# A change to a kernel

A Trainium2 kernel in raw Bass. Each change is traced through the code before it is run; then its result is given, and at the end why.

## The inputs

From the reference program:

~~~python
kernel_name = 'mk_decoder_preln_d2_seqx_r4_3b2358'
~~~

The reference program's inputs, by name, type and shape:

~~~text
x: float32 [16, 112, 512]
ctx_2048: float32 [16, 375, 512]
mask_BxSx4224_bf0: bool [16, 112, 1056]
L0_attn_weight_qkv: float32 [768, 512]
L0_attn_weight_proj: float32 [512, 512]
L0_xattn_ln_w: float32 [512]
L0_xattn_ln_b: float32 [512]
L0_xattn_wq: float32 [2048, 512]
L0_xattn_wq_scale: float32 []
L0_xattn_q_in_scale: float32 [512]
L0_xattn_wqx: float32 [2048, 512]
L0_xattn_wqx_scale: float32 []
L0_xattn_qx_in_scale: float32 [512]
L0_xattn_wk: float32 [1024, 512]
L0_xattn_wk_scale: float32 []
L0_xattn_k_in_scale: float32 [512]
L0_xattn_wv: float32 [1024, 512]
L0_xattn_wv_scale: float32 []
L0_xattn_v_in_scale: float32 [512]
L0_xattn_w_kv_x: float32 [2048, 512]
L0_xattn_qln_w: float32 [128]
L0_xattn_qln_b: float32 [128]
L0_xattn_kln_w: float32 [128]
L0_xattn_kln_b: float32 [128]
L0_xattn_qxln_w: float32 [128]
L0_xattn_qxln_b: float32 [128]
L0_xattn_kxln_w: float32 [128]
L0_xattn_kxln_b: float32 [128]
L0_xattn_wproj: float32 [512, 4096]
L0_xattn_proj_w_scale: float32 []
L0_xattn_proj_in_scale: float32 []
L0_xattn_proj_smooth: float32 [4096]
L0_ffn_gate_w: float32 [512, 8]
L0_ffn_w1: float32 [8, 512, 448]
L0_ffn_w2: float32 [8, 448, 512]
L0_ffn_w3: float32 [8, 512, 448]
L0_ffn_sw1: float32 [512, 448]
L0_ffn_sw2: float32 [448, 512]
L0_ffn_sw3: float32 [512, 448]
L0_ffn_expert_bias: float32 [8]
L1_attn_Wq: float32 [512, 512]
L1_attn_bq: float32 [512]
L1_attn_Wk: float32 [512, 512]
L1_attn_bk: float32 [512]
L1_attn_Wv: float32 [512, 512]
L1_attn_bv: float32 [512]
L1_attn_Wo: float32 [512, 512]
L1_attn_bo: float32 [512]
L1_xattn_wq: float32 [512, 512]
L1_xattn_wk: float32 [512, 512]
L1_xattn_wv: float32 [512, 512]
L1_xattn_wo: float32 [512, 512]
L1_ffn_W_up: float32 [2048, 512]
L1_ffn_W_gate: float32 [2048, 512]
L1_ffn_W_down: float32 [512, 2048]
~~~

## The kernel

This version passes the check below. Parts that the changes do not touch are left out, as marked.

~~~python
from contextlib import ExitStack
import concourse.bass as bass
from concourse import mybir
from concourse.alu_op_type import AluOpType as ALU
F32 = mybir.dt.float32
F32R = mybir.dt.float32r
BF16 = mybir.dt.bfloat16
U16 = mybir.dt.uint16
I32 = mybir.dt.int32
ACT = mybir.ActivationFunctionType
AX = mybir.AxisListType
P = 128
B = 16
S = 112
# ... lines 15 to 23 left out
def product(pe, out, lhs, rhs, first, last):
    pairs = [(lhs[0], rhs[0])]
    if len(lhs) > 1:
        pairs.append((lhs[1], rhs[0]))
    if len(rhs) > 1:
        pairs.append((lhs[0], rhs[1]))
    for n, (a, b) in enumerate(pairs):
        mm = pe.matmul(out, a, b, start=first and n == 0, stop=last and n == len(pairs) - 1)
    return mm
# ... lines 33 to 51 left out
        self.banks = ctx.enter_context(nc.psum_tensor("bank", [P, 8, 512], F32))
        self.ps = [self.banks[:, i, :] for i in range(8)]
        self.ident = self.sb(ctx, "ident", [P, P], F32)
        self.half = self.sb(ctx, "minus_half", [P, 32], F32)
# ... lines 56 to 77 left out
def constants(k):
    nc = k.nc
    zeroed = k.sem("const_zeroed")
    with nc.Block() as block:
        @block.gpsimd
        def _(pool):
# ... lines 84 to 87 left out
            pool.affine_select(out=k.ident[:], in_=k.ident[:], compare_op=ALU.not_equal, fill=1.0,
                               base=0, pattern=[[-1, P]], channel_multiplier=1).then_inc(zeroed, 1)
            pool.wait_ge(zeroed, 4)
def grouped_attention(k, x, following, raw, zT, mask, yrow, ahead):
    nc, ps = k.nc, k.ps
# ... lines 93 to 102 left out
    with ExitStack() as ctx:
# ... lines 104 to 115 left out
        stats = sb("next_stats", [T, 2, 6])
# ... lines 117 to 127 left out
        def unit_bank(n):
            return 6 + n % 2 if n < 10 else (6, 4)[n % 2]
# ... lines 130 to 134 left out
        def _(pe):
# ... lines 136 to 141 left out
            def project_unit(n):
                g, part, m = n // 8, (wq, wk)[n % 8 // 4], n % 4
# ... lines 144 to 158 left out
            def scores(t):
                pe.wait_ge(s["unit_taken"], 8 * (t // GROUP + 1))
                wait(pe, s["scores_masked"], 4 * t)
                for c in range(4):
                    for r in range(4):
                        rows = slice(32 * r, 32 * r + 32)
# ... lines 165 to 179 left out
            def weigh_values(t):
                pe.wait_ge(s["probsT_ready"], 4 * t + 4)
                pe.wait_ge(s["v_taken"], min(t + GROUP, B))
                for c in range(4):
                    for r in range(4):
                        h = 4 * c + r
                        mm = pe.matmul(tiled(7)[32 * r:32 * r + 32, c, :], v[:, t % GROUP, 32 * h:32 * h + 32],
                                       probT[:, r, c, :], start=True, stop=True)
                mm.then_inc(s["outT_in_psum"], 1)
            def project_out(t):
                pe.wait_ge(s["out_low"], t + 2)
                pe.wait_ge(s["unit_taken"], min(2 * t + 11, 32))
                wait(pe, s["x_done"], t)
# ... lines 193 to 212 left out
            for t in range(B):
# ... lines 214 to 217 left out
                if 11 + 2 * t < 32:
                    wait(pe, s["x_done"], t)
# ... lines 220 to 231 left out
        def _(act):
# ... lines 233 to 238 left out
            def take_unit(n):
                act.wait_ge(s["unit_in_psum"], n + 1)
                g, m = n // 8, n % 4
                out, col, by = ((qT, m, scale), (kT, DC + m, 1.0))[n % 8 // 4]
# ... lines 243 to 300 left out
        def _(dve):
            def normalise(b):
                wait(dve, s["zT_in_psum"], b - 1)
                if b >= READY:
                    dve.wait_ge(s["first_rooted"], 1 if b < 8 else 2 if b < LATE else 3)
                dve.tensor_scalar(z[:, b % 2], x[:, b, :], k.mean_var[0:T, b, 0:1], k.rstd[0:T, b:b + 1],
                                  ALU.subtract, ALU.mult).then_inc(s["z_ready"], 1)
            def weight_low(c, turn):
                n = following_number(c)
                dve.wait_ge(s["w_high"], turn)
                dve.tensor_tensor(following.raw_low[:, n % RAW, :], raw[:, n % RAW, :],
                                  flat(following.high_of(n)).bitcast(F32), ALU.subtract).then_inc(s["w_low"], 1)
            def measure_first(a, e):
                for b in range(a, e):
                    dve.bn_stats(first_stats[:, b, :], x[:, b, :]).then_inc(s["first_stat"], 1)
# ... lines 316 to 328 left out
            def z_low(b):
                dve.wait_ge(s["z_high"], b + 1)
                high = zT[0][:, b // GROUP % 2, :, of_batch(b)]
                dve.tensor_tensor(zT[1][:, b // GROUP % 2, :, of_batch(b)], tiled(z_bank(b)), high.bitcast(F32),
                                  ALU.subtract).then_inc(s["z_low"], 1)
            def tops(t):
                dve.wait_ge(s["scores_in_psum"], t + 1)
                wait(dve, s["probsT_in_psum"], 4 * (t - 1))
                for r in range(4):
                    dve.tensor_tensor(prob[:, t % 2, r], tiled(r)[0:T], mask[:, None, :].to_broadcast([T, 4, T]),
                                      ALU.add).then_inc(s["scores_masked"], 1)
# ... lines 340 to 346 left out
            def out_low(t):
                dve.wait_ge(s["out_high"], t + 2)
                dve.tensor_tensor(oT[1][:], tiled(7), oT[0][:].bitcast(F32), ALU.subtract).then_inc(s["out_low"], 1)
            def add_out(t):
                dve.wait_ge(s["y_in_psum"], t + 2)
                dve.wait_ge(s["x_biased"], t + 1)
                dve.tensor_tensor(x[:, t, :], ps[6][0:T, :], x[:, t, :], ALU.add).then_inc(s["x_done"], 1)
            def measure_next(t):
                dve.wait_ge(s["x_done"], t + 1)
                dve.bn_stats(stats[:, t % 2], x[:, t, :]).then_inc(s["next_stat"], 1)
                dve.wait_ge(s["next_stat"], t + 1)
                dve.bn_aggr(k.mean_var[0:T, t, :], stats[:, t % 2]).then_inc(s["next_centre"], 1)
                dve.wait_ge(s["next_centre"], t + 1)
                dve.tensor_scalar(ve[:, t:t + 1], k.mean_var[0:T, t, 1:2], EPS, None, ALU.add).then_inc(s["next_vareps"], 1)
            dve.tensor_scalar(bias_cols[:, 0:DC], bias_cols[:, 0:DC], scale, None, ALU.mult).then_inc(s["cols_scaled"], 1)
# ... lines 362 to 368 left out
            dve.tensor_tensor(oT[1][:], bias_cols[:, 2 * DC:3 * DC, None].to_broadcast([P, DC, T]),
                              oT[0][:].bitcast(F32), ALU.subtract).then_inc(s["out_low"], 1)
# ... lines 371 to 387 left out
            dve.tensor_tensor(bias_o[:], ps[6][0:T, :], bias_o[:], ALU.add).then_inc(s["bias_ready"], 1)
# ... lines 389 to 402 left out
        def _(pool):
            def divide(t):
                for r in range(4):
                    pool.wait_ge(s["inverse_ready"], 2 * t + r // 2 + 1)
                    pool.tensor_tensor(prob[:, t % 2, r], prob[:, t % 2, r],
                                       inverse[:, r, :, None].to_broadcast([T, 4, T]), ALU.mult).then_inc(s["probs_ready"], 1)
            def add_bias(t):
                pool.wait_ge(s["z_ready"], t + 1)
                pool.tensor_tensor(x[:, t, :], x[:, t, :], bias_o[:], ALU.add).then_inc(s["x_biased"], 1)
# ... lines 412 to 435 left out
        def _(sp):
            for i, place, rows, to in late_pieces():
                sp.dma_start(prob[to, 1].rearrange("p r c t -> p (r c t)")[:, i * D:(i + 1) * D], yrow[rows, place, :]).then_inc(s["late_landed"], 16)
# ... lines 439 to 449 left out
KEYS = 375
HALF_HEADS = 8
FP8_MAX = 448.0
NT = S * B // P
QS, KS, VS, OS = (range(DC * i, DC * i + DC) for i in range(4))
# ... lines 455 to 467 left out
class HalfWeights:
# ... lines 469 to 475 left out
        self.scaled = [piece for piece in self.by_pool if self.scale_of(*piece) is not None]
# ... lines 477 to 493 left out
    def round_high(self, act, half, which):
        for i in which:
            raw, out, scale = piece_of(*self.raw, i), piece_of(*self.high, i), self.scale_of(half, i)
            act.wait_ge(self.k.weight_landed[i], 16 * (half + 1))
            if (half, i) in self.scaled:
                act.wait_ge(self.k.piece_scaled, self.scaled.index((half, i)) + 1)
                scale = None
            act.activation(out, raw, ACT.Copy, scale=1.0 if scale is None else scale).then_inc(self.k.piece_high, 1)
    def low_by_pool(self, pool, half, which):
        for i in which:
            pool.wait_ge(self.k.piece_high, self.every.index((half, i)) + 1)
            pool.tensor_tensor(piece_of(*self.low, i), piece_of(*self.raw, i), piece_of(*self.high, i).bitcast(F32),
                               ALU.subtract).then_inc(self.k.piece_low_pool, 1)
    def low_by_dve(self, dve, half, which):
        for i in which:
            scale = self.scale_of(half, i)
            dve.wait_ge(self.k.piece_high, self.every.index((half, i)) + 1)
            dve.scalar_tensor_tensor(out=piece_of(*self.low, i), in0=piece_of(*self.raw, i),
                                     scalar=1.0 if scale is None else scale, in1=piece_of(*self.high, i).bitcast(F32),
                                     op0=ALU.mult, op1=ALU.subtract).then_inc(self.k.piece_low_dve, 1)
# ... lines 514 to 519 left out
def normed_attention(k, name, x, x1, inputs, io, phase, weights, arriving, products_of):
    nc, ps = k.nc, k.ps
    raw_scale, in_inverse, in_affine, smooth_inverse, proj_scale, head_ln = products_of
    own = phase == "self"
# ... lines 524 to 529 left out
    wo_parts = [w_ for w_ in (wo[:], wo_low[:])]
    STEPS = 2 * B
    KT, KN = (1, S) if own else (3, KEYS // 3)
    NK = KT * KN
    H, GR = HALF_HEADS, HALF_HEADS // 2
# ... lines 535 to 538 left out
    U = 2 + 2 * KT
    LU = 2 + KT
    UNIT_BANK = [0, 1, 4, 0] if own else [n % 2 for n in range(U)]
# ... lines 542 to 545 left out
    Y_BANK = 5 if own else 6
    NV = 3 if own else 1
# ... lines 548 to 553 left out
    with ExitStack() as ctx:
        def sb(n, shape, dt=F32):
            return k.sb(ctx, f"{name}_{n}", shape, dt)
        xq = sb("xq", [P, NV, DC, S], F32R)
        if not own:
            ctx_part = [sb(f"ctx_part{i}", [P, DC, NK], F32R) for i in range(2)]
        stats = sb("stats", [P, LU, 4, 6])
        mv = sb("mv", [P, LU, 4, 2])
        ve = sb("ve", [P, LU, 4])
        rstd = sb("rstd", [P, LU, 4])
        qn = sb("qn", [S, H, P])
        kn = sb("kn", [KN, KT, GR, P])
        v = sb("v", [KN, KT, GR * P])
        qT = sb("qT", [P, H, S])
        kT = sb("kT", [P, GR, NK])
        carry = sb("carry", [1, 1])
        neg_max = sb("neg_max", [S, H])
        total = sb("total", [S, H])
        inverse = sb("inverse", [S, H])
        prob = sb("prob", [S, SLOTS, HS, NK])
        probT_rows = sb("probT", [P, 2, KT, 4 if own else 2, S])
        probT = probT_rows[0:KN]
        scaled = sb("scaled", [P, H, S])
        clipped = probT_rows[:, 0].rearrange("p j a t -> p (j a t)").bitcast(BF16).rearrange("p (h t) -> p h t", t=S) \
# ... lines 578 to 583 stand in the diff
            step(1, True)
            with eng.Fori(2, B - 2) as g:
                step(g, True)
            for g in range(B - 2, B + 2):
                step(g, True)
            apart = STEPS - 2 if own else STEPS - 1
            with eng.Fori(B + 2, apart) as g:
                step(g, True, B)
            for g in range(apart, STEPS):
                step(g, g < STEPS - 1, B)
        def sequence(g, base=0):
            return g % B if isinstance(g, int) else g - base
        def fixed(g):
# ... lines 597 to 604 stand in the diff
            return ps[2 + t % 3]
        def probs_bank(t):
            if own:
                return ps[5] if t == 0 else ps[2]
            return ps[4] if t == NS - 1 else ps[5]
        def probsT_of(pair, j):
            if own:
                return probT[:, pair // 2, 0, 2 * (pair % 2):2 * (pair % 2) + 2, :].rearrange("p a t -> p (a t)")
            return probT[:, pair % 2, j, :, :].rearrange("p a t -> p (a t)")
        @block.sync
        def _(sp):
            pieces = [weight_pieces(io, half) for half in range(HALVES)]
            def load(g, base=0):
                wait(sp, s["xq_ready"], g)
                sp.dma_start(xq_raw[:], inputs[:, bass.ds(sequence(g, base), 1)].rearrange("p b t n -> p (b t n)"))\
                    .then_inc(k.xq_landed, 16)
                wait(sp, s["ctx_low"], g)
                sp.dma_start(ctx_raw[:], io["ctxT"][bass.ds(sequence(g, base), 1)]
                             .rearrange("b p (c n) -> p (b c) n", c=DC)).then_inc(k.ctx_landed, 16)
            def replace(half, last):
                for which, unit in ((QS, 2), (KS, LU), (VS, U)):
                    sp.wait_ge(s["unit_in_psum"], U * last + unit)
                    weights.load(sp, pieces[half], which)
            def replace_out(half, last):
                sp.wait_ge(s["y_in_psum"], last + 1)
                weights.load(sp, pieces[half], OS)
            if own:
# ... lines 632 to 639 left out
                sp.wait_ge(s["xq_ready"], STEPS)
                sp.wait_ge(s["xv_ready"], STEPS)
# ... lines 642 to 660 left out
        def _(pool):
            def root(b, n):
                rows = unit_rows(n)
                pool.wait_ge(s["centre"], 4 * (LU * b + n + 1))
                pool.tensor_tensor(ve[0:rows, n, :], mv[0:rows, n, :, 1], k.eps[0:rows, 0:4], ALU.add)\
                    .then_inc(s["vareps"], 1)
                pool.wait_ge(s["vareps"], LU * b + n + 1)
                pool.tensor_tensor(rstd[0:rows, n, :], ve[0:rows, n, :], k.half[0:rows, 0:4], ALU.pow)\
                    .then_inc(s["rooted"], 1)
            def round_cat(b):
                pool.wait_ge(s["cat_magic"], b + 1)
                pool.tensor_tensor(scaled[:], clipped, magic[:], ALU.add).then_inc(s["cat_shifted"], 1)
                pool.wait_ge(s["cat_shifted"], b + 1)
                pool.tensor_tensor(catq[:], scaled[:], magic[:], ALU.subtract).then_inc(s["cat_rounded"], 1)
            def step(g, one_more, base=0):
                at = g % B if isinstance(g, int) else None
                half = half_of(g, base)
                for n in range(LU if one_more else 0):
                    if not own and fixed(g) == B - 1 and n in (0, 3):
                        weights.low_by_pool(pool, half + 1, KS if n == 0 else VS)
# ... lines 681 to 687 stand in the diff
                root(0, n)
            over_loop(pool, step)
# ... lines 690 to 696 stand in the diff
                if opening and n == 2:
                    weights.wait_low(pe, half_of(b), KS)
                if opening and n == LU:
                    weights.wait_low(pe, half_of(b), VS)
                if n == 2 and not own:
                    pe.wait_ge(s["ctx_low"], b + 1)
                if n == LU and own:
                    pe.wait_ge(s["xv_ready"], b + 1)
                last = max((m for m in range(n) if UNIT_BANK[m] == UNIT_BANK[n]), default=None)
# ... lines 706 to 712 stand in the diff
                for c in range(DC):
                    if opening and n == 0:
                        weights.wait_low(pe, half_of(b), QS[c:c + 1])
                    if n < 2:
                        lhs, rhs = [xq[:, 0, c, :]], [h[:, c, n * 512:(n + 1) * 512] for h in wq]
                    else:
                        key = n < LU
                        j = (n - 2) % KT
                        rhs = [h[:, c, 0:512] for h in (wk if key else wv)]
                        lhs = [xq[:, 1 if key else 2, c, :]] if own else \
                            [h[:, c, j * KN:(j + 1) * KN] for h in ctx_part]
                    mm = product(pe, bank, lhs, rhs, c == 0, c == DC - 1)
                mm.then_inc(s["unit_in_psum"], 1)
            def turn(b):
                for g in range(2):
                    pe.wait_ge(s["normed"], LU * b + g + 1)
                    if not own:
                        wait(pe, s["cat_scaled"], 2 * b)
                    for h in range(4):
                        mm = pe.transpose(ps[TBANK[g]][:, h * S:(h + 1) * S], qn[:, 4 * g + h, :], k.ident[0:S, 0:S])
                    mm.then_inc(s["turned_in_psum"], 1)
                pe.wait_ge(s["normed"], LU * b + LU)
                for n, groups in enumerate(KG):
                    for i, g in enumerate(groups):
                        for j in range(KT):
                            at = (i * KT + j) * KN
# ... lines 739 to 749 stand in the diff
                if t == 0:
                    pe.wait_ge(s["turned_ready"], TG * b + TG)
                if t >= 3:
                    pe.wait_ge(s["exp_done"], NS * b + t - 2)
                for i in range(HS):
# ... lines 755 to 758 left out
            def turn_probs(b, t):
                pe.wait_ge(s["probs_ready"], NS * b + t + 1)
                if own:
                    if t == 0:
                        wait(pe, s["x_done"], b - 1)
                else:
                    wait(pe, s["probsT_ready"], NS * b + min(t, NS - 2))
                for i in range(HS):
                    for j in range(KT):
                        at = (i * KT + j) * S
# ... lines 769 to 771 left out
            def weigh_values(b, pair):
                if pair == 0:
                    pe.wait_ge(s["v_ready"], KT * (b + 1))
                    if own:
                        wait(pe, s["cat_scaled"], 2 * b)
                    else:
                        wait(pe, s["x_done"], b)
                pe.wait_ge(s["probsT_ready"], NS * b + (2 * pair + 1) // HS + 1)
                at = (pair % 2) * 2 * S
                for j in range(KT):
                    mm = pe.matmul(ps[6 + pair // 2][:, at:at + 2 * S], v[:, j, pair * P:(pair + 1) * P],
                                   probsT_of(pair, j), start=j == 0, stop=j == KT - 1)
                if pair % 2:
                    mm.then_inc(s["cat_in_psum"], 1)
            def step(b, one_more, base=0):
                first = isinstance(b, int) and b == 0
                if own:
                    turn(b)
                    unit(b, LU)
                    scores(b, 0)
                    scores(b, 1)
                    if one_more:
                        unit(b + 1, 0)
                        unit(b + 1, 1)
                    turn_probs(b, 0)
# ... lines 797 to 807 stand in the diff
                        weigh_values(b - 1, GR - 1)
                    unit(b, LU + 1)
                    turn(b)
                    unit(b, LU + 2)
                    scores(b, 0)
                    scores(b, 1)
                    if not first:
                        project_out(b - 1)
                    for t in range(NS):
# ... lines 817 to 821 left out
                        if t >= 3 and t % 2 == 1:
                            weigh_values(b, (t - 3) // 2)
            for n in range(LU):
# ... lines 825 to 830 left out
        def _(act):
            def cast(b, base=0):
                if not own:
                    act.wait_ge(k.xq_landed, 16 * b + 16)
                wait(act, s["unit_in_psum"], U * (b - 1) + LU)
                if own:
                    source = inputs[:, 0:2, bass.ds(sequence(b, base), 1)].rearrange("p v b c t -> p v (b c t)")
                    act.activation(xq[:, 0:NQ].rearrange("p v c t -> p v (c t)"), source, ACT.Copy).then_inc(s["xq_ready"], 1)
                else:
                    act.activation(xq[:, 0].rearrange("p c (t s) -> p t c s", s=8),
                                   xq_raw[:].rearrange("p (t c s) -> p t c s", c=DC, s=8), ACT.Copy)\
                        .then_inc(s["xq_ready"], 1)
            def cast_for_values(b, base=0):
                wait(act, s["unit_in_psum"], U * b)
                act.activation(xq[:, 2].rearrange("p c t -> p (c t)"),
                               inputs[:, 2, bass.ds(sequence(b, base), 1)].rearrange("p b c t -> p (b c t)"), ACT.Copy)\
                    .then_inc(s["xv_ready"], 1)
            def split_ctx(b):
                act.wait_ge(k.ctx_landed, 16 * b + 16)
                wait(act, s["unit_in_psum"], U * b)
                act.activation(ctx_part[0][:], ctx_raw[:], ACT.Copy).then_inc(s["ctx_high"], 1)
            def take_values(b, j):
# ... lines 853 to 859 stand in the diff
                    if n < 2:
                        out = qT[:, 4 * n:4 * n + 4, :].rearrange("p h t -> p (h t)")
                        at = ln_q
                    else:
                        out = kT[:, KG[n - 2][0]:KG[n - 2][-1] + 1, :].rearrange("p g t -> p (g t)")
                        at = ln_k
                    act.activation(out, ps[TBANK[n]][:, 0:out.shape[1]], ACT.Identity, scale=head_ln[:, at:at + 1],
                                   bias=head_ln[:, at + 1:at + 2]).then_inc(s["turned_ready"], 1)
            def exponential(b, t):
# ... lines 869 to 871 left out
                for i in range(HS):
                    h = HS * t + i
                    op = act.activation(prob[:, t % SLOTS, i, :], score_bank(t)[0:S, i * NK:(i + 1) * NK], ACT.Exp,
                                        bias=neg_max[:, h:h + 1], accum_out=total[:, h:h + 1])
                op.then_inc(s["exp_done"], 1)
            def take_probsT(b, t):
                act.wait_ge(s["probsT_in_psum"], NS * b + t + 1)
                if own:
                    wait(act, s["cat_shifted"], b)
# ... lines 881 to 885 left out
            def step(b, one_more, base=0):
                at = b % B if isinstance(b, int) else None
# ... lines 888 to 907 left out
                if one_more:
                    if own:
                        cast_for_values(b + 1, base)
                    else:
                        split_ctx(b + 1)
                for t in range(NS):
# ... lines 914 to 916 left out
                    if changing and t == 0:
                        weights.round_high(act, half + 1, VS)
                    if not own and fixed(b) == B - 1 and t == 3:
                        weights.round_high(act, half + 1, VS)
                    if not own and at == 0 and t == 3:
                        weights.scale_raw(act, half, OS)
                        weights.round_high(act, half, OS)
                if not own and fixed(b) == B - 2:
# ... lines 925 to 935 stand in the diff
            def split_ctx(b):
                dve.wait_ge(s["ctx_high"], b + 1)
                dve.tensor_tensor(ctx_part[1][:], ctx_raw[:], ctx_part[0][:].bitcast(F32), ALU.subtract)\
                    .then_inc(s["ctx_low"], 1)
            def measure(b, n):
# ... lines 941 to 947 stand in the diff
                dve.tensor_copy(carry[0:1, :], k.eps[0:1, 0:1])
                for h in range(4):
                    dve.bn_aggr(mv[0:rows, n, h, :], stats[0:rows, n, h, :]).then_inc(s["centre"], 1)
            def normalise(b, n):
                rows = unit_rows(n)
                if n == 0:
                    wait(dve, s["turned_in_psum"], TG * b)
# ... lines 955 to 961 stand in the diff
                dve.wait_ge(s["scores_in_psum"], NS * b + t + 1)
                dve.tensor_reduce(neg_max[:, HS * t:HS * (t + 1)],
                                  score_bank(t)[0:S, 0:HS * NK].rearrange("p (h n) -> p h n", h=HS), AX.X, ALU.max,
                                  negate=True).then_inc(s["minus_max"], 1)
            def invert(b, t):
                dve.wait_ge(s["exp_done"], NS * b + t + 1)
                dve.reciprocal(inverse[:, HS * t:HS * (t + 1)], total[:, HS * t:HS * (t + 1)]).then_inc(s["inverse"], 1)
            def probabilities(b, t):
                dve.wait_ge(s["inverse"], NS * b + t + 1)
                slot = prob[:, t % SLOTS]
                if own:
                    dve.tensor_tensor(slot, slot, inverse[:, HS * t:HS * (t + 1), None].to_broadcast([S, HS, NK]),
                                      ALU.mult).then_inc(s["probs_ready"], 1)
                else:
                    dve.tensor_scalar(slot[:, 0, :], slot[:, 0, :], inverse[:, t:t + 1], None, ALU.mult)\
                        .then_inc(s["probs_ready"], 1)
            def scale_cat(b, i, base=0):
                smooth = smooth_inverse[:, H * half_of(b, base):][:, 0:H]
                dve.wait_ge(s["cat_in_psum"], 2 * b + i + 1)
                if i == 0:
                    wait(dve, s["cat_rounded"], b)
                dve.tensor_tensor(scaled[:, 4 * i:4 * i + 4, :], ps[6 + i][:, 0:4 * S].rearrange("p (h t) -> p h t", t=S),
                                  smooth[:, 4 * i:4 * i + 4, None].to_broadcast([P, 4, S]), ALU.mult)\
                    .then_inc(s["cat_scaled"], 1)
            def round_cat(b):
                dve.wait_ge(s["cat_scaled"], 2 * b + 2)
                dve.tensor_scalar(clipped, scaled[:], FP8_MAX, -FP8_MAX, ALU.min, ALU.max).then_inc(s["cat_clipped"], 1)
                dve.wait_ge(s["cat_clipped"], b + 1)
                dve.tensor_scalar(magic[:].bitcast(U16), clipped.bitcast(U16), 0x7F80, 0x7F80,
                                  ALU.bitwise_and, ALU.bitwise_and).then_inc(s["cat_exponent"], 1)
# ... lines 992 to 997 stand in the diff
                    dve.wait_ge(s["x_landed"], 16)
                rows = x[:, bass.ds(sequence(b, base), 1), :].rearrange("p b d -> p (b d)")
                dve.tensor_tensor(rows, ps[Y_BANK][0:S, :], rows, ALU.add).then_inc(s["x_done"], 1)
            def step(b, one_more, base=0):
                first = isinstance(b, int) and b == 0
                at = b % B if isinstance(b, int) else None
                half = half_of(b, base)
                if not own and fixed(b) == B - 1:
# ... lines 1006 to 1011 stand in the diff
                probabilities(b, 0)
                if own:
# ... lines 1014 to 1019 stand in the diff
                        measure(b + 1, 1)
                        aggregate(b + 1, 1)
                        normalise(b + 1, 0)
                        measure(b + 1, 2)
                        aggregate(b + 1, 2)
# ... lines 1025 to 1036 stand in the diff
                        weights.low_by_dve(dve, half + 1, QS[0:2])
                    scale_cat(b, 0, base)
                else:
                    invert(b, 1)
                    probabilities(b, 1)
                    if one_more:
                        split_ctx(b + 1)
                    if not first:
                        add_out(b - 1, base)
                    for t in range(NS):
# ... lines 1047 to 1051 left out
                        if one_more and t - 1 in NEXT_AT:
                            normalise(b + 1, NEXT_AT[t - 1])
                        if t + AHEAD == NS - 1:
                            invert(b, NS - 1)
                            probabilities(b, NS - 1)
                        if one_more:
                            if t in NEXT_AT:
                                measure(b + 1, NEXT_AT[t])
# ... lines 1060 to 1068 stand in the diff
            else:
                split_ctx(0)
# ... lines 1071 to 1081 stand in the diff
    if own:
        k.next_stage()
EXPERTS = 8
HID = 448
HC = 4
TOKENS = B * S
# ... lines 1088 to 1090 left out
LEAD = SHARED // 2
TILES = SHARED + SPARSE
SETS = SPARSE + 2
UP_COLS = DC * HID
# ... lines 1095 to 1108 left out
CHUNKS = {chunk(part, j): (part, j) for j in range(SETS) for part in "UGD"}
# ... lines 1110 to 1138 left out
def expert_layer(k, x, io, wt, raw, yrow, following):
    nc, ps = k.nc, k.ps
# ... lines 1141 to 1164 left out
    def spent(eng, n):
        if n < 0:
            return
        part, j = CHUNKS[n]
        last = LEAD - 1 if j == 0 else LEAD - 1 + j
        eng.wait_ge(s[{"U": "up_in_psum", "G": "gate_in_psum", "D": "y_in_psum"}[part]], last + 1)
    with ExitStack() as ctx:
# ... lines 1172 to 1179 left out
        stats = sb("stats", [S, B, 6])
# ... lines 1181 to 1193 left out
        both = sb("both", [S, 8 + B, E])
        sums = [sb(f"sums{i}", [S, 8 + B, E]) for i in range(2)]
        before = sb("before", [S, S])
# ... lines 1197 to 1222 left out
        def _(sp):
            def load_weights(n):
                part, j = CHUNKS[n]
                wait(sp, s["w_low"], n - RAW + 1)
                at = {"U": 0, "G": UP_COLS, "D": 2 * UP_COLS}[part]
# ... lines 1228 to 1237 left out
            def load_rows(i):
                if is_shared(i):
                    at = shared_rows(i)
# ... lines 1241 to 1250 left out
            def store_rows(i):
                sp.wait_ge(s["y_ready"], i + 1)
                if is_shared(i):
                    at = shared_rows(i)
# ... lines 1255 to 1284 left out
        def _(pool):
# ... lines 1286 to 1306 left out
            for n in range(2 * B):
                pool.wait_ge(s["scaled"], n + 1)
# ... lines 1309 to 1336 left out
        def _(pe):
# ... lines 1338 to 1353 left out
            def rise(i, part, bank, used, sem):
# ... lines 1355 to 1418 left out
        def _(act):
# ... lines 1420 to 1469 left out
            act.activation(a[:], a[:], ACT.Exp).then_inc(s["exp_done"], 1)
# ... lines 1471 to 1492 left out
        def _(dve):
            def measure(g):
                for b in range(4 * g, 4 * g + 4):
                    dve.bn_stats(stats[:, b, :], x[:, b, :]).then_inc(s["stat"], 1)
                for b in range(4 * g, 4 * g + 4):
                    dve.wait_ge(s["stat"], b + 1)
                    dve.bn_aggr(k.mean_var[0:S, b, :], stats[:, b, :]).then_inc(s["centre"], 1)
# ... lines 1500 to 1502 left out
            def normalise(b):
                dve.wait_ge(s["rooted"], b // 4 + 1)
                if b >= 8:
                    dve.wait_ge(s["rzT_in_psum"], b - 7)
                    dve.wait_ge(z_stored[b % 8], 16)
                dve.tensor_scalar(side[:, b % 8, :], x[:, b, :], k.mean_var[0:S, b, 0:1], k.rstd[0:S, b:b + 1],
                                  ALU.subtract, ALU.mult).then_inc(s["z_ready"], 1)
            def z_low(b):
                dve.wait_ge(s["z_high"], b + 1)
                dve.tensor_tensor(by_group(b // 4, 1)[:, :, b % 4, :],
                                  ps[b % 4][:, 0:DC * S].rearrange("p (c t) -> p c t", t=S),
                                  by_group(b // 4, 0)[:, :, b % 4, :].bitcast(F32), ALU.subtract).then_inc(s["z_low"], 1)
            def split_low(n):
                dve.wait_ge(s["w_high"], n + 1)
                w = chunk_cols(n)
                dve.tensor_tensor(wt[:, PLACES[n % 4], 1, 0:w], raw[:, n % RAW, 0:w], wt[:, PLACES[n % 4], 0, 0:w].bitcast(F32),
                                  ALU.subtract).then_inc(s["w_low"], 1)
            def following_low(n, turn):
                dve.wait_ge(s["next_high"], turn + 1)
                dve.tensor_tensor(following.raw_low[:, n % RAW, :], raw[:, n % RAW, :],
                                  flat(following.high_of(n)).bitcast(F32), ALU.subtract).then_inc(s["next_low"], 1)
# ... lines 1524 to 1539 left out
            def scale_rows(n):
# ... lines 1541 to 1545 left out
                dve.tensor_scalar(side[:, n % 8, :], x[:, b, :], k.mean_var[0:S, b, 0:1], scaled_by[:, c, b:b + 1],
                                  ALU.subtract, ALU.mult).then_inc(s["scaled"], 1)
            def add_rows(n):
# ... lines 1549 to 1551 left out
                dve.tensor_tensor(x[:, b, :], side[:, n % 8, :], x[:, b, :], ALU.add).then_inc(s["x_added"], 1)
                if (c, b) == (1, READY - 1):
                    measure_next(n + 1)
            def measure_next(added):
                dve.wait_ge(s["x_added"], added)
                for b in range(READY):
                    dve.bn_stats(stats[:, b, :], x[:, b, :]).then_inc(s["next_stat"], 1)
                for b in range(READY):
                    dve.wait_ge(s["next_stat"], b + 1)
                    dve.bn_aggr(k.mean_var[0:S, b, :], stats[:, b, :]).then_inc(s["next_centre"], 1)
                dve.wait_ge(s["next_centre"], READY)
                dve.tensor_scalar(ve[:, 0:READY], k.mean_var[0:S, 0:READY, 1], EPS, None, ALU.add).then_inc(s["next_vareps"], 1)
# ... lines 1564 to 1618 left out
            dve.tensor_tensor(sums[1][:, 8:, :], sums[0][:, 8:, :], sums[0][:, 0:B, :], ALU.add).then_inc(s["counted"], 1)
# ... lines 1620 to 1680 left out
def wide_attention_layer(k, x, io, stream, magnitudes):
    nc, ps = k.nc, k.ps
    JN, J = KEYS // 3, 3
    NK = KEYS + S
# ... lines 1685 to 1691 left out
    with ExitStack() as ctx:
        def sb(n, shape, dt=F32):
            return k.sb(ctx, f"wide_{n}", shape, dt)
        weights = [[sb(f"w{n}{i}", [P, DC, D], F32R) for i in range(2)] for n in "qkvo"]
# ... lines 1696 to 1714 left out
        stats = sb("stats", [S, 6])
# ... lines 1716 to 1724 left out
        def _(sp):
# ... lines 1726 to 1736 left out
            for m in range(MLP_SLOTS):
                at = (1 + m) * MLP_COLS
                sp.dma_start(stream[:, at:at + MLP_COLS], io["L1f"][m]).then_inc(s["ahead_landed"], 16)
# ... lines 1740 to 1746 left out
        def _(pool):
            for part in allT:
                pool.memset(part[:, :, NK:NK + 1].bitcast(F32), 0.0).then_inc(s["padded"], 1)
# ... lines 1750 to 1756 left out
        def _(pe):
# ... lines 1758 to 1762 left out
            def rows(b, bank, w, sem):
# ... lines 1764 to 1768 left out
            def turn(b, bank, source, taken, sem):
# ... lines 1770 to 1778 left out
            def project_out(b):
                wait(pe, s["x_done"], b)
# ... lines 1781 to 1849 left out
        def _(act):
# ... lines 1851 to 1867 left out
            def take_v(b):
                act.wait_ge(s["v_in_psum"], b + 1)
                wait(act, s["out_in_psum"], b)
                act.activation(v[0][:], ps[2][0:S, :], ACT.Copy).then_inc(s["v_ready"], 1)
# ... lines 1872 to 1925 left out
        def _(dve):
# ... lines 1927 to 1931 left out
            def normalise(b):
                wait(dve, s["zT_in_psum"], b)
                dve.tensor_scalar(z[:], x[:, b, :], k.mean_var[0:S, b, 0:1], k.rstd[0:S, bass.ts(b, 1)],
                                  ALU.subtract, ALU.mult).then_inc(s["z_ready"], 1)
            def z_low(b):
                dve.wait_ge(s["z_high"], b + 1)
                dve.tensor_tensor(zT[1][:], tiled(6), zT[0][:].bitcast(F32), ALU.subtract).then_inc(s["z_low"], 1)
            def out_low(b):
                dve.wait_ge(s["out_high"], b + 1)
                dve.tensor_tensor(oT[1][:], tiled(6), oT[0][:].bitcast(F32), ALU.subtract).then_inc(s["out_low"], 1)
# ... lines 1942 to 1945 left out
            def turned_low(b):
                dve.wait_ge(s["q_ready"], b + 1)
                dve.tensor_tensor(qT[1][:], tiled(4), qT[0][:].bitcast(F32), ALU.subtract).then_inc(s["q_low"], 1)
# ... lines 1949 to 1955 left out
            def v_low(b):
                dve.wait_ge(s["v_ready"], b + 1)
                dve.tensor_tensor(v[1][:], ps[2][0:S, :], v[0][:].bitcast(F32), ALU.subtract).then_inc(s["v_low"], 1)
# ... lines 1959 to 1963 left out
            def add_out(b):
                dve.wait_ge(s["y_in_psum"], b + 1)
                dve.tensor_tensor(x[:, b, :], ps[7][0:S, :], x[:, b, :], ALU.add).then_inc(s["x_done"], 1)
            def measure_next(b):
                dve.wait_ge(s["x_done"], b + 1)
                dve.bn_stats(stats[:], x[:, b, :]).then_inc(s["next_stat"], 1)
                dve.wait_ge(s["next_stat"], b + 1)
                wait(dve, s["next_vareps"], b)
                dve.bn_aggr(centre[:], stats[:]).then_inc(s["next_centre"], 1)
                dve.wait_ge(s["next_centre"], b + 1)
                dve.tensor_copy(k.mean_var[0:S, b, 0:1], centre[:, 0:1])
                dve.tensor_scalar(ve[:, bass.ts(b, 1)], centre[:, 1:2], EPS, None, ALU.add).then_inc(s["next_vareps"], 1)
# ... lines 1976 to 2020 left out
MLP_COLS = 3 * D
MLP_SLOTS = 4
def ternary_mlp_layer(k, x, io, stream, magnitudes):
    nc, ps = k.nc, k.ps
    GB = 4
    G = B // GB
# ... lines 2027 to 2031 left out
    with ExitStack() as ctx:
# ... lines 2033 to 2037 left out
        half = k.sb(ctx, "mlp_half_scale", [P, 2, 3], F32)
# ... lines 2039 to 2050 left out
        def raw(m, n):
            at = (1 + m % MLP_SLOTS) * MLP_COLS + n * D
# ... lines 2053 to 2122 left out
        def _(dve):
            def normalise(g, j):
                b = GB * g + j
                wait(dve, s["zT_in_psum"], GB * (g - 1) + j + 1)
                dve.tensor_scalar(z[:, j, :], x[:, b, :], k.mean_var[0:S, b, 0:1], k.rstd[0:S, bass.ts(b, 1)],
                                  ALU.subtract, ALU.mult).then_inc(s["z_ready"], 1)
# ... lines 2129 to 2184 left out
        def _(sp):
            for m in range(MLP_SLOTS, MC):
                sp.wait_ge(s["sign"], 3 * (m - MLP_SLOTS) + 3)
                at = (1 + m % MLP_SLOTS) * MLP_COLS
# ... lines 2189 to 2196 left out
def open_first_layer(k, io, place, xt, w, wo, mask, mask4, ident16, zeros, cols, products_of):
# ... lines 2198 to 2207 left out
    with ExitStack() as ctx:
        raw = place[:].rearrange("p c n -> p (c n)")[:, 0:1024 * len(pieces)].rearrange("p (i n) -> p i n", n=1024)
        stats = k.sb(ctx, "open_stats", [P, NT, 6], F32)
# ... lines 2211 to 2213 left out
        def _(sp):
            rows = io["x_by_position"].rearrange("(t p) d -> p t d", p=P)
# ... lines 2216 to 2283 left out
def first_layer(k, io, weights, in_place, xt, x1, xq, wqkv, wo, mask4, ident16, in_affine, zeros):
    nc, ps = k.nc, k.ps
# ... lines 2286 to 2292 left out
    with ExitStack() as ctx:
# ... lines 2294 to 2303 left out
        stats = sb("stats", [T, 6])
        mv = sb("mv", [T, NT, 2])
# ... lines 2306 to 2310 left out
        magic = sb("magic", [P, 4, DC * T], BF16)
        shifted = sb("shifted", [P, 4, DC * T])
# ... lines 2313 to 2316 left out
        def part(w, c, cols):
# ... lines 2318 to 2349 left out
        def _(pe):
# ... lines 2351 to 2390 left out
            def weigh_values(t):
                pe.wait_ge(s["probsT_ready"], t + 1)
                pe.wait_ge(s["scores_turned"], min(t + 2, NT))
                wait(pe, s["out_low"], t)
                for r in range(4):
                    for j in range(4):
                        mm = pe.matmul(ps[j][strip(r), 0:4 * NEAR], kv[strip(j), t % 3, P + 32 * r:P + 32 * r + 32],
                                       probT[strip(j), t % 2, r].rearrange("p c t -> p (c t)"), start=True, stop=True)
                mm.then_inc(s["outT_in_psum"], 1)
# ... lines 2400 to 2494 left out
        def _(dve):
            def normalise(t):
                wait(dve, s["zT_in_psum"], t)
                dve.tensor_scalar(z[:], xt[:, t, :], k.mean_var[:, t, 0:1], k.rstd[:, t:t + 1],
                                  ALU.subtract, ALU.mult).then_inc(s["z_ready"], 1)
# ... lines 2500 to 2525 left out
                dve.tensor_tensor(xt[:, t, :], ps[7], xt[:, t, :], ALU.add).then_inc(s["x_done"], 1)
# ... lines 2527 to 2546 left out
                dve.tensor_scalar(yt, yt, FP8_MAX, -FP8_MAX, ALU.min, ALU.max).then_inc(s["clipped"], 1)
# ... lines 2548 to 2554 left out
                dve.tensor_tensor(flat(shifted[:]), yt, flat(magic[:]), ALU.add).then_inc(s["shifted"], 1)
# ... lines 2556 to 2600 left out
def decoder(nc, io):
    with ExitStack() as top:
# ... lines 2603 to 2608 left out
        rows = k.sb(top, "x", [P, B, D], F32)
        with ExitStack() as cross:
# ... lines 2611 to 2629 left out
            with ExitStack() as ctx:
                xq = k.sb(ctx, "xq_self", [P, 3, B, DC, S], BF16)
# ... lines 2632 to 2668 left out
def kernel(**inputs):
# ... lines 2670 to 2716 left out
    io = {n: nc.dram_tensor(f"in_{n}", v.shape, _mybir.dt.from_np(v.dtype), kind="ExternalInput").ap()
# ... lines 2718 to 2723 left out
~~~

## The check

Each version is built for the chip and then run in the instruction-level simulator with its race detector on. The run must end, and the outputs must be finite and agree with the reference within bounds. A version can fail by a data race, a semaphore race, a deadlock, NaN or inf, wrong values, a read of memory that it has not written, or a refusal by the build. The simulator fills memory that was never written with NaN and refuses most reads of bytes that still belong to an earlier tile. The race detector takes semaphore waits and drains, with what follows from them, as order. Queue order serves between TensorE's matmuls and transposes, except in the row-tile case below; on another engine it does not order a compute instruction's write after an earlier compute instruction's read, whatever the distance. It also counts as data races, when nothing orders them, two engines on one PSUM bank and 32-partition quadrant, reads included; two matmuls from different row tiles of one tiling mode into one bank and quadrant; and two Pool instructions in which different Q7 cores both read or both write the same 16 partitions, the cores being counted from each operand's start partition. A wait on an engine's compute instruction covers its earlier compute instructions. Most reads of SBUF or PSUM bytes last written under another tensor's name are refused, padding included.

## Change 1, to the kernel above

~~~diff
--- before.py
+++ after.py
@@ -578,6 +578,7 @@
             if own else sb("clipped", [P, H, S], BF16)[:]
         magic = sb("magic", [P, H, S], BF16)
         catq = sb("catq", [P, H, S], F32R)
+        spare = xq.rearrange("p v c t -> p (v c) t") if own else ctx_part[0]
         block = ctx.enter_context(nc.Block())
         def over_loop(eng, step):
             step(0, True)
@@ -597,8 +598,15 @@
             return g if isinstance(g, int) else None
         def half_of(g, base=0):
             return base_half + (g // B if isinstance(g, int) else base // B)
-        def unit_bank(n):
-            return ps[UNIT_BANK[n]]
+        def last_catq(h):
+            return spare[:, h, :] if own else spare[:, h // 2, h % 2 * S:h % 2 * S + S]
+        def last_catq_half(i):
+            return spare[:, 4 * i:4 * i + 4, :] if own else \
+                spare[:, 2 * i:2 * i + 2, 0:2 * S].rearrange("p a (h t) -> p a h t", t=S)
+        def opens(b, n):
+            return isinstance(b, int) and b == 0 and n < LU
+        def unit_bank(b, n):
+            return ps[n] if opens(b, n) and not own else ps[UNIT_BANK[n]]
         def unit_rows(n):
             return S if n < 2 else KN
         def score_bank(t):
@@ -681,7 +689,8 @@
                     if not own and at == 0 and n == 3:
                         weights.low_by_pool(pool, half, OS)
                     root(g + 1, n)
-                round_cat(g)
+                if fixed(g) != STEPS - 1:
+                    round_cat(g)
                 if fixed(g) == 0:
                     k.clear_past_semaphores(pool)
             for n in range(LU):
@@ -690,7 +699,7 @@
         @block.tensor
         def _(pe):
             def unit(b, n):
-                bank = unit_bank(n)[0:unit_rows(n), :]
+                bank = unit_bank(b, n)[0:unit_rows(n), :]
                 opening = isinstance(b, int) and b % B == 0
                 if n == 0:
                     pe.wait_ge(s["xq_ready"], b + 1)
@@ -706,7 +715,9 @@
                 entry = b
                 if last is None:
                     last, entry = max(m for m in range(U) if UNIT_BANK[m] == UNIT_BANK[n]), b - 1
-                if last >= LU:
+                if opens(b, n):
+                    pass
+                elif last >= LU:
                     wait(pe, s["v_ready"], KT * entry + last - LU + 1)
                 else:
                     wait(pe, s["normed"], LU * entry + last + 1)
@@ -739,11 +750,16 @@
                             mm = pe.transpose(ps[TBANK[2 + n]][:, at:at + KN], kn[:, j, g, :], k.ident[0:KN, 0:KN])
                     mm.then_inc(s["turned_in_psum"], 1)
             def project_out(b):
+                at_end = fixed(b) == STEPS - 1
                 pe.wait_ge(s["cat_rounded"], b + 1)
+                if at_end:
+                    pe.wait_ge(s["x_done"], b)
                 for h in range(H):
+                    if at_end and h == H // 2:
+                        pe.wait_ge(s["cat_rounded"], STEPS + 1)
                     if isinstance(b, int) and b % B == 0 and h % 2 == 0:
                         weights.wait_low(pe, half_of(b), OS[h // 2:h // 2 + 1])
-                    mm = product(pe, ps[Y_BANK][0:S, :], [catq[:, h, :]], [part[:, h, :] for part in wo_parts],
+                    mm = product(pe, ps[Y_BANK][0:S, :], [last_catq(h) if at_end else catq[:, h, :]], [part[:, h, :] for part in wo_parts],
                                  h == 0, h == H - 1)
                 mm.then_inc(s["y_in_psum"], 1)
             def scores(b, t):
@@ -797,11 +813,15 @@
                     if one_more:
                         unit(b + 1, 2)
                     turn_probs(b, 1)
+                    if fixed(b) == STEPS - 1:
+                        for pair in range(GR):
+                            weigh_values(b, pair)
                     if not first:
                         pe.wait_ge(s["probsT_ready"], NS * b + 1)
                         project_out(b - 1)
-                    for pair in range(GR):
-                        weigh_values(b, pair)
+                    if fixed(b) != STEPS - 1:
+                        for pair in range(GR):
+                            weigh_values(b, pair)
                 else:
                     unit(b, LU)
                     if not first:
@@ -853,7 +873,7 @@
                 act.wait_ge(s["unit_in_psum"], U * b + LU + j + 1)
                 if not own and j == 0:
                     wait(act, s["cat_in_psum"], 2 * b)
-                act.activation(v[:, j, :], unit_bank(LU + j)[0:KN, :], ACT.Copy).then_inc(s["v_ready"], 1)
+                act.activation(v[:, j, :], unit_bank(b, LU + j)[0:KN, :], ACT.Copy).then_inc(s["v_ready"], 1)
             def take_turned(b):
                 for n in range(TG):
                     act.wait_ge(s["turned_in_psum"], TG * b + n + 1)
@@ -925,11 +945,11 @@
                     weights.round_high(act, half + 1, QS)
                     weights.round_high(act, half + 1, KS)
             cast(0)
-            act.preload_act_table(ACT.Exp)
             if own:
                 cast_for_values(0)
             else:
                 split_ctx(0)
+            act.preload_act_table(ACT.Exp)
             over_loop(act, step)
         @block.vector
         def _(dve):
@@ -941,7 +961,7 @@
                 rows = unit_rows(n)
                 dve.wait_ge(s["unit_in_psum"], U * b + n + 1)
                 for h in range(4):
-                    dve.bn_stats(stats[0:rows, n, h, :], unit_bank(n)[0:rows, h * P:(h + 1) * P]).then_inc(s["stat"], 1)
+                    dve.bn_stats(stats[0:rows, n, h, :], unit_bank(b, n)[0:rows, h * P:(h + 1) * P]).then_inc(s["stat"], 1)
             def aggregate(b, n):
                 rows = unit_rows(n)
                 dve.wait_ge(s["stat"], 4 * (LU * b + n + 1))
@@ -955,7 +975,7 @@
                 dve.wait_ge(s["rooted"], LU * b + n + 1)
                 for h in range(4):
                     out = qn[:, 4 * n + h, :] if n < 2 else kn[:, n - 2, h, :]
-                    op = dve.tensor_scalar(out, unit_bank(n)[0:rows, h * P:(h + 1) * P], mv[0:rows, n, h, 0:1],
+                    op = dve.tensor_scalar(out, unit_bank(b, n)[0:rows, h * P:(h + 1) * P], mv[0:rows, n, h, 0:1],
                                            rstd[0:rows, n, h:h + 1], ALU.subtract, ALU.mult)
                 op.then_inc(s["normed"], 1)
             def top(b, t):
@@ -992,6 +1012,25 @@
                 dve.wait_ge(s["cat_exponent"], b + 1)
                 dve.tensor_scalar(magic[:], magic[:], 2.0 ** -6, 1.5 * 2.0 ** 20, ALU.max, ALU.mult)\
                     .then_inc(s["cat_magic"], 1)
+            def round_last(i):
+                b = STEPS - 1
+                part = slice(4 * i, 4 * i + 4)
+                dve.wait_ge(s["cat_scaled"], 2 * b + i + 1)
+                dve.tensor_scalar(clipped[:, part], scaled[:, part], FP8_MAX, -FP8_MAX, ALU.min, ALU.max)\
+                    .then_inc(s["cat_clipped"], 1)
+                dve.wait_ge(s["cat_clipped"], b + i + 1)
+                dve.tensor_scalar(magic[:, part].bitcast(U16), clipped[:, part].bitcast(U16), 0x7F80, 0x7F80,
+                                  ALU.bitwise_and, ALU.bitwise_and).then_inc(s["cat_exponent"], 1)
+                dve.wait_ge(s["cat_exponent"], b + i + 1)
+                dve.tensor_scalar(magic[:, part], magic[:, part], 2.0 ** -6, 1.5 * 2.0 ** 20, ALU.max, ALU.mult)\
+                    .then_inc(s["cat_magic"], 1)
+                dve.wait_ge(s["cat_magic"], b + i + 1)
+                dve.tensor_tensor(scaled[:, part], clipped[:, part], magic[:, part], ALU.add).then_inc(s["cat_shifted"], 1)
+                dve.wait_ge(s["cat_shifted"], b + i + 1)
+                out, shifted, by = last_catq_half(i), scaled[:, part], magic[:, part]
+                if not own:
+                    shifted, by = (t.rearrange("p (a h) t -> p a h t", h=2) for t in (shifted, by))
+                dve.tensor_tensor(out, shifted, by, ALU.subtract).then_inc(s["cat_rounded"], 1)
             def add_out(b, base=0):
                 dve.wait_ge(s["y_in_psum"], b + 1)
                 if own and isinstance(b, int) and b == 0:
@@ -1006,6 +1045,8 @@
                     weights.low_by_dve(dve, half + 1, QS)
                 top(b, 0)
                 top(b, 1)
+                if own and fixed(b) == STEPS - 1:
+                    weights.low_by_dve(dve, half + 1, QS[2:3])
                 if own and fixed(b) == B - 1:
                     weights.low_by_dve(dve, half + 1, KS)
                 invert(b, 0)
@@ -1014,6 +1055,8 @@
                     if one_more:
                         measure(b + 1, 0)
                         aggregate(b + 1, 0)
+                    if fixed(b) == STEPS - 1:
+                        weights.low_by_dve(dve, half + 1, QS[3:4])
                     invert(b, 1)
                     probabilities(b, 1)
                     if one_more:
@@ -1025,12 +1068,18 @@
                         normalise(b + 1, 1)
                     if fixed(b) == STEPS - 1:
                         weights.low_by_dve(dve, half + 1, KS)
-                    if at == B - 1:
+                        for i in range(2):
+                            scale_cat(b, i, base)
+                            round_last(i)
+                    if at == B - 1 and fixed(b) != STEPS - 1:
                         weights.low_by_dve(dve, half + 1, VS)
                     if fixed(b) in (0, B + 1):
                         weights.low_by_dve(dve, half, OS)
                     if not first:
                         add_out(b - 1, base)
+                    if fixed(b) == STEPS - 1:
+                        weights.low_by_dve(dve, half + 1, VS)
+                        return
                     if one_more:
                         normalise(b + 1, 2)
                     if at == B - 2:
@@ -1060,9 +1109,14 @@
                                 aggregate(b + 1, NEXT_AT[t])
                         if t == 6:
                             scale_cat(b, 0, base)
+                            if fixed(b) == STEPS - 1:
+                                round_last(0)
                 scale_cat(b, 1, base)
+                if fixed(b) == STEPS - 1:
+                    round_last(1)
+                    return
                 round_cat(b)
-                if own and at == B - 2:
+                if own and fixed(b) == B - 2:
                     weights.low_by_dve(dve, half + 1, QS[2:4])
             if own:
                 weights.low_by_dve(dve, 0, QS)
@@ -1071,11 +1125,11 @@
             for n in range(LU):
                 measure(0, n)
                 aggregate(0, n)
-                if own and n == 0:
-                    weights.low_by_dve(dve, 0, KS)
-                normalise(0, n)
-            if own:
-                weights.low_by_dve(dve, 0, VS)
+                if own:
+                    weights.low_by_dve(dve, 0, (KS, VS, ())[n])
+                if n:
+                    normalise(0, n - 1)
+            normalise(0, LU - 1)
             over_loop(dve, step)
             add_out(STEPS - 1, B)
             dve.wait_ge(s["x_done"], STEPS)
~~~

### Trace

1. Hunks in order.
   - `spare` aliases `xq` (own, [128, 12, 112]) or `ctx_part[0]` (cross, [128, 4, 375]).
   - `last_catq`, `last_catq_half`, `opens`, and `unit_bank(b, n)`, with banks 0 to 4 for the cross opening.
   - Pool skips `round_cat` at step 31.
   - PE `unit` skips bank waits when `opens`. `project_out(31)` gains waits on `x_done` and `cat_rounded`. In own step 31 `weigh_values` precedes `project_out(30)`.
   - ACT: `unit_bank` signature and `preload_act_table` moved.
   - DVE: `round_last(i)`, moved `low_by_dve` calls, `scale_cat` before `add_out(30)` in own, early returns, and a reordered prologue.

2. Shapes of `spare`. Own: heads 0..7 land in slots 0..7 of 12, and half i in slots 4i..4i+3. Cross: head h goes to row h//2, columns (h%2)*112, ending at 224 of 375. Half i covers rows 2i, 2i+1 and columns 0:224, split to [128, 2, 2, 112], and `scaled` and `magic` are split alike. Reader and writer name the same bytes. The dtype is F32R, as `catq` had. `xq.rearrange` is called on the result of `sb`; the language allows rearranging a tensor, though the definition of `k.sb`, which `sb` calls, is not printed.

3. Can `round_last(0)` overwrite `xq` or `ctx_part[0]` while PE still reads them? DVE has passed `cat_in_psum >= 2*31+1 = 63`, raised by `weigh_values(31, 1)`. All units of step 31 sit earlier on PE, and no unit of step 32 exists. The ACT casts were waited on by those units. DVE's own read in `split_ctx(31)` raised `ctx_low`, on which PE waited. The write is ordered.

4. `clipped` in own lies over `probT_rows[:, 0]`. Half 0 is bytes 0..895 and half 1 bytes 896..1791, both in slot 0. Pairs 0 and 1 read slot 0 and both are done at count 63. Pairs 2 and 3 read slot 1. ACT's write to slot 0 in step 31 waits `cat_shifted >= 31`, from Pool's step 30. No overlap remains.

5. Semaphore values in `round_last`. `cat_clipped`, `cat_exponent` and `cat_magic` each stand at 31 after steps 0..30. Waits of `b + i + 1` give 32 and 33, one increment each. `cat_shifted` and `cat_rounded` reach 31 by Pool and then 33 by DVE. Could DVE's increment meet the wait `cat_rounded >= 31`? `scale_cat(31, 0)` first waits `cat_rounded >= 31`, so Pool's increments, `cat_shifted` included, are all complete before DVE's first. The increments are ordered.

6. Hazards inside `round_last`. The clip reads `scaled[:, part]`, and the later add overwrites it after three waits. `magic` is rewritten after waits each time. Pool's earlier reads of `magic`, `clipped` and `scaled` end by `cat_rounded` 31. The last subtract waits `cat_shifted`. The two halves are disjoint in every buffer.

7. `project_out(31)`. Heads 0..3 need `cat_rounded >= 32`, and heads 4..7 need `STEPS + 1 = 33`. In own, `scale_cat` now precedes `add_out(30)`, so the old ordering of bank 5 is gone. The new `x_done >= 31` replaces it, and steps 0..30 give exactly 31. In cross, Y is bank 6: `scale_cat(31, 0)` read bank 6 before count 32, and `scale_cat(31, 1)` reads bank 7. There is no bank conflict.

8. Deadlock in own step 31? DVE waits for `cat_in_psum` 63 and 64 before `add_out(30)`. PE raises them before `project_out(30)`. They need `turn_probs(31, 0)`, which waits `x_done >= 30`, supplied by `add_out(29)` in DVE step 30. `cat_scaled >= 62` also comes from step 30. `probs_ready` 64 is issued earlier in DVE step 31. PE then runs `project_out(30)` on `cat_rounded` 31, and `add_out(30)` follows. No cycle. Had `weigh_values` stayed after `project_out(30)` this would still run, since bank 5 is free by `probsT_ready >= 63`.

9. Deadlock in cross step 31? Pair 0 waits `x_done >= 31`, which DVE gives before its t loop. Pairs 0 and 1 are issued at t = 3 and 5, and DVE asks at t = 6. PE does not need DVE's `round_last(0)` for t = 7.

10. Cross opening banks. Units 0..4 of b = 0 write banks 0..4 with no wait. The readers use `unit_bank(b, n)` with the same b. Unit 5 goes to bank 1: last = 3, so `normed >= 4` covers unit 1's reader. Unit 6 goes to bank 0: `normed >= 5`. Unit 7 goes to bank 1: `v_ready >= 1`. Transposes and scores in banks 2 to 4 begin after `unit(b, LU + 1)`, hence after `normed >= 5`, so unit 2, 3 and 4 readers are done whatever `TBANK` is. For own, opening banks stay 0, 1, 4 and are distinct; the skipped waits were for counts of zero or less.

11. DVE prologue. Own order is QS, KS, VS as before, so `piece_low_dve` counts keep their meaning. VS now precedes `normalise(0, 0)`. Does ACT round VS of half 0 only after something DVE normalises? The printed ACT prologue rounds nothing, yet QS is needed by unit 0, so the high parts come from an earlier stage or an unseen opening line. That is not decidable from the print, though the QS case suggests it is ready early. In cross, `normalise(0, n-1)` follows `aggregate(0, n)`; Pool roots go in n order and PE no longer waits, so nothing blocks.

12. Moved pieces in step 31. QS[0:2] is at step 30, then QS[2:3], QS[3:4], KS, VS: the same order. `at == B - 2` became `fixed(b) == B - 2`, so QS[2:4] at step 30 is not repeated. Low QS[2:4] is overwritten after `top(31, ...)`, past units 0 and 1; VS low after `unit(31, LU)`, which precedes the weighing. The early return in own skips only calls meant for other steps, plus `scale_cat` and `round_last`, already performed, and `round_cat`, which `round_last` replaces.

13. `preload_act_table(Exp)` now follows Copy activations. The Trainium skill's activation page says cheap functions such as copy sit in every set, so results do not change.

14. Weighing. No fault found. The riskiest new access is the write of `spare` over matmul operands, closed by `dve.wait_ge(s["cat_in_psum"], 2 * b + i + 1)`. Residual doubt lies in the unseen rounding of VS for half 0 and `rearrange` on `xq`. The forecast is a pass.

Verdict before the run: it passes the check (chance of passing: 82 in 100).

### Result

The version passed the check. It also gave the right result on a Trainium2 chip.

## Why change 1 passed

A near version failed with a data race:

~~~text
PsumBankConflict: PSUM bank conflict (core 0): DVE READ(bank) and the earlier PE WRITE(bank) both use PSUM bank 5, partitions 0-31, and nothing orders them: the earlier instruction is PE instruction #3741 and engine DVE is only synchronized with PE instructions through #3734.
Prior Instruction I-4558 :  PE Matmult out=[dt.float32@bank_set+2560:[[4096, 112], [1, 512]]] in=[dt.float32r@wo_set+1536:[[4096, 128], [1, 512]], dt.float32r@self_xq_set+336:[[1344, 128], [1, 112]]] start_tensor_calc=False stop_tensor_calc=False tile_size=(128, 128) tile_position=(0, 0) 
[cut]
~~~

From that version to this one:

~~~diff
--- before.py
+++ after.py
@@ -751,7 +751,9 @@
                     mm.then_inc(s["turned_in_psum"], 1)
             def project_out(b):
+                at_end = fixed(b) == STEPS - 1
                 pe.wait_ge(s["cat_rounded"], b + 1)
+                if at_end:
+                    pe.wait_ge(s["x_done"], b)
                 for h in range(H):
-                    at_end = fixed(b) == STEPS - 1
                     if at_end and h == H // 2:
                         pe.wait_ge(s["cat_rounded"], STEPS + 1)
~~~

The place that could most easily have broken is PSUM bank 5 at the end of the "self" phase, where `Y_BANK = 5 if own else 6`. In the last own step `scale_cat` and `round_last` now come before `add_out(b - 1, base)` on DVE. `cat_rounded` can therefore reach 32 while DVE has not yet read `ps[Y_BANK]` for step 30. PE's `project_out(31)`, waiting only on `cat_rounded >= 32`, could start writing bank 5 again.

The lines that keep it right are `if at_end:` and `pe.wait_ge(s["x_done"], b)`. With b = 31, the count needs the `add_out` calls of steps 0 to 30, so the last read of bank 5 before this product is finished.

The near version lacks exactly this wait. Its message names a DVE read of `bank` and an earlier PE write in bank 5, partitions 0-31. The write is a matmul of `wo_set` with `self_xq_set`. Only the last product takes its operand from `xq` through `last_catq`, so the write is `project_out(31)`; the DVE read is likely `add_out(30)`, which the message does not name. The deciding rule, that two engines on one bank and 32-partition quadrant need an order, comes from the check; the PSUM page states the same hazard for the chip.

The trace in hindsight. The forecast was right. Step 7 decided it: it saw that moving `scale_cat` ahead of `add_out(30)` removes the old order on bank 5, and that `x_done >= 31` restores it.

Step 14 called the `spare` write the riskiest access. That write is ordered, but the run that failed points to bank 5, which step 7 had closed.

Step 8, "need `turn_probs(31, 0)`, which waits `x_done >= 30`": correct, since the line is `wait(pe, s["x_done"], b - 1)`.



Step 11 rested on left-out lines for the rounding of VS, and step 2 on the unprinted `k.sb`; the pass settles both for this build. Step 10 left the `TBANK` values open and closed without them.

To carry over. When a change moves a wait-carrying step ahead of another reader of a PSUM bank, check whether the semaphore that gated the next write to that bank still implies that the reader has finished, and count the wait that replaces it.
